# A change to a kernel

A Trainium2 kernel in raw Bass. Each change is traced through the code before it is run; then its result is given, and at the end why.

## The inputs

From the reference program:

~~~python
kernel_name = 'mk_decoder_postln_d1_seqx_r8_56c187'
~~~

The reference program's inputs, by name, type and shape:

~~~text
x: float32 [16, 128, 128]
ctx_1024: float32 [16, 128, 128]
L0_attn_W_Q: float32 [16, 64, 128]
L0_attn_b_Q: float32 [16, 64]
L0_attn_W_K: float32 [16, 64, 128]
L0_attn_b_K: float32 [16, 64]
L0_attn_W_V: float32 [16, 64, 128]
L0_attn_b_V: float32 [16, 64]
L0_attn_W_O: float32 [16, 128, 64]
L0_attn_b_O: float32 [128]
L0_xattn_Wq: float32 [1024, 128]
L0_xattn_bq: float32 [1024]
L0_xattn_Wk: float32 [1024, 128]
L0_xattn_bk: float32 [1024]
L0_xattn_Wv: float32 [1024, 128]
L0_xattn_bv: float32 [1024]
L0_xattn_Wo: float32 [128, 1024]
L0_xattn_bo: float32 [128]
L0_ffn_routing_token: float32 [128]
L0_ffn_light_gamma: float32 [128]
L0_ffn_light_w1: float32 [128, 64]
L0_ffn_light_b1: float32 [64]
L0_ffn_light_w2: float32 [64, 128]
L0_ffn_light_b2: float32 [128]
L0_ffn_heavy_gamma: float32 [128]
L0_ffn_heavy_w1: float32 [128, 512]
L0_ffn_heavy_b1: float32 [512]
L0_ffn_heavy_w2: float32 [512, 128]
L0_ffn_heavy_b2: float32 [128]
~~~

## The kernel

This version passes the check below. Parts that the changes do not touch are left out, as marked.

~~~python
from contextlib import ExitStack
import concourse.bass as bass
from concourse import mybir
B, T, D = 16, 128, 128
H, DH = 16, 64
HD = H * DH
NC = HD // 128
HALF = T // 2
IH, J, K = 2, 4, 8
FH, FL = 512, 64
NF = FH // 128 + 1
GB = 4
BANK = 512
EPS = 1e-5
NG = B // GB
def build(nc, x_nat, x_t, ctx_t, w_qk, w_v, w_o, b_qk, b_v, b_o,
          w2_q, w2_k, w2_v, w2_o, b2_q, b2_k, b2_v, b2_o,
          w_up, g_light, g_heavy, w_down, w_down_light, b_up, bd_light, bd_heavy,
          ident_in, perm_in, mask_in, own_j_in, out):
    fp32 = mybir.dt.float32
    fp32r = mybir.dt.float32r
    ALU = mybir.AluOpType
    ACT = mybir.ActivationFunctionType
    AX = mybir.AxisListType
    ctx = ExitStack()
    with ctx:
        def sb(name, shape, dtype=fp32):
            return ctx.enter_context(nc.sbuf_tensor(name, shape, dtype))
        def sem(name):
            return ctx.enter_context(nc.semaphore(name))
        wqk_hi, wqk_lo = (sb("wqk_" + part, [128, 2 * HD], fp32r) for part in ("hi", "lo"))
        wv_hi, wv_lo = (sb("wv_" + part, [128, HD], fp32r) for part in ("hi", "lo"))
        wk2_hi, wk2_lo = (sb("wk2_" + part, [128, HD], fp32r) for part in ("hi", "lo"))
        wv2_hi, wv2_lo = (sb("wv2_" + part, [128, HD], fp32r) for part in ("hi", "lo"))
        wo = sb("wo", [128, NC * D])
        wq2 = sb("wq2", [128, HD])
        wo2 = sb("wo2", [128, K * D])
        wup = sb("wup", [128, FH + FL])
        wdn = sb("wdn", [128, (NF - 1) * D])
        wdl = sb("wdl", [FL, D])
        bqk = sb("bqk", [128, 2 * NC])
        bv = sb("bv", [128, NC])
        bo_row = sb("bo_row", [128, D])
        bq2 = sb("bq2", [128, NC])
        bk2 = sb("bk2", [128, NC])
        bv2_row = sb("bv2_row", [128, HD])
        bo2_row = sb("bo2_row", [128, D])
# ... lines 48 to 56 left out
        eps = sb("eps", [128, 4])
        xg, xg_hi, xg_lo = sb("xg", [128, GB * T]), sb("xg_hi", [128, GB * T], fp32r), sb("xg_lo", [128, GB * T], fp32r)
        cg, cg_hi, cg_lo = sb("cg", [128, GB * T]), sb("cg_hi", [128, GB * T], fp32r), sb("cg_lo", [128, GB * T], fp32r)
        xres = [sb(f"xres{i}", [T, D]) for i in range(2)]
        qt = sb("qt", [128, NC * GB * T])
        kt = sb("kt", [128, NC * GB * T])
        v = [sb(f"v{i}", [T, HD]) for i in range(2)]
        p = sb("p", [T, H * T])
# ... lines 65 to 67 left out
        pt = sb("pt", [T, H * T])
        ot = sb("ot", [128, NC * T])
        t1 = sb("t1", [T, D])
        st1 = sb("st1", [T, 6])
# ... lines 72 to 79 left out
        v2s = sb("v2s", [T, HD])
        v2 = sb("v2", [128, J * 2 * IH * DH])
        s2 = sb("s2", [128, IH * K * H])
        p2 = sb("p2", [128, IH * K * H])
# ... lines 84 to 93 left out
        x2 = sb("x2", [T, D])
# ... lines 95 to 103 left out
        st3 = sb("st3", [T, GB * 6])
        mv3 = sb("mv3", [T, GB * 2])
        ve3 = sb("ve3", [T, GB])
        rs3 = sb("rs3", [T, GB])
        wqk, wv, wk2, wv2 = pt, p, ot, v2
        ps = ctx.enter_context(nc.psum_tensor("ps", [128, 8 * BANK], fp32))
        def bank(n, cols=BANK, banks=1):
            return ps[:, n * BANK:n * BANK + (banks - 1) * BANK + cols]
        T_BANK = [7, 0, 1, 6]
        V_BANK = [7, 0]
        PV_BANK = [1, 6]
        S_BANK = [7, 0, 1, 6]
        V2, O, PT2, X1T, PV2, Q2, O2, S2 = [2, 3], 4, 5, 2, [3, 4], [5, 2], 3, 4
        BLOCK_BANKS = {"A": [3, 4, 5, 2], "B": [2, 3, 4, 5], "C": [2, 3, 4, 5], "D": [2, 3, 4, 5],
                       "E": [2, 3, 4, 5], "F": [2, 3, 4, 5]}
        def dve_count(group, blk, r):
            return 8 * group + 2 * "ABCD".index(blk) + r + 1
        def k2_dve_count(group, blk, r):
            return 4 * group + 2 * "EF".index(blk) + r + 1
        def k2_act_count(group, blk, r):
            return 4 * group + 2 * "EF".index(blk) + r - 1
        def k2_half(c, h2, ih, src):
            return (kb[64 * ih:64 * ih + 64, :].rearrange("p (b t e g) -> p b t e g", b=GB, e=2, g=H)[:, :, :, ih, 2 * c + h2],
                    src.rearrange("p (b e t) -> p b e t", b=GB, e=2)[64 * h2:64 * h2 + 64, :, ih, :])
        def ot2_half(ih):
            return (ot2[:].rearrange("p (k h e) -> p k h e", k=K, h=H)[:, :, :, ih * J:(ih + 1) * J].rearrange("p k h j -> p j k h"),
                    bank(PV2[ih]).rearrange("p (j k h) -> p j k h", j=J, k=K))
        def act_count(group, blk, r):
            return 8 * group + 2 * "ABCD".index(blk) + r - 1
        H_BANK, X2T_BANK, Y_BANK = [0, 1], 6, 7
        in_xres = [sem(f"in_xres{i}") for i in range(2)]
# ... lines 135 to 154 left out
        x_hi, x_lo, c_hi, c_lo, w_hi, w_lo = (sem(n) for n in ("x_hi", "x_lo", "c_hi", "c_lo", "w_hi", "w_lo"))
        mm_qk, mm_v, mm_s, mm_t, mm_pv, mm_o = (sem(n) for n in ("mm_qk", "mm_v", "mm_s", "mm_t", "mm_pv", "mm_o"))
        mm_x1t, mm_k2, mm_q2, mm_v2, mm_s2 = (sem(n) for n in ("mm_x1t", "mm_k2", "mm_q2", "mm_v2", "mm_s2"))
        mm_pt2, mm_pv2, mm_o2, mm_x2t = (sem(n) for n in ("mm_pt2", "mm_pv2", "mm_o2", "mm_x2t"))
# ... lines 159 to 169 left out
        sum2x_ready, stats2_ready, mv2_ready, ve2_ready, rs2_ready = (
            sem(n) for n in ("sum2x_ready", "stats2_ready", "mv2_ready", "ve2_ready", "rs2_ready"))
        x2_ready, ss_ready, ssm_ready, rn_ready, xn_ready, xnt_ready, x2b_ready = (
            sem(n) for n in ("x2_ready", "ss_ready", "ssm_ready", "rn_ready", "xn_ready", "xnt_ready", "x2b_ready"))
        own_picked, zeroed, half_set, bq_scaled, wup_scaled, bd_summed = (sem(n) for n in ("own_picked", "zeroed", "half_set", "bq_scaled", "wup_scaled", "bd_summed"))
        ht_ready, y_read, stats3_ready, mv3_ready, ve3_ready, rs3_ready, out_ready = (
            sem(n) for n in ("ht_ready", "y_read", "stats3_ready", "mv3_ready", "ve3_ready", "rs3_ready", "out_ready"))
        block = ctx.enter_context(nc.Block())
        FIRST_LOOPED, LAST_LOOPED, LAST = 3, 14, B + 1
        def run_steps(eng, step):
            for s in range(FIRST_LOOPED):
                step(s, s // 2, s // GB, s % GB, s < B, 1 <= s <= B, s >= 2)
            with eng.Fori(0, (LAST_LOOPED + 1 - FIRST_LOOPED) // GB) as i:
                for n in range(FIRST_LOOPED, FIRST_LOOPED + GB):
                    step(GB * i + n, GB // 2 * i + n // 2, i + n // GB, n % GB, True, True, True)
            for s in range(LAST_LOOPED + 1, LAST):
                step(s, s // 2, s // GB, s % GB, s < B, 1 <= s <= B, s >= 2)
        SPLITS = ([(wqk, wqk_hi, wqk_lo, u, in_wqk[u]) for u in range(4)] + [(wv, wv_hi, wv_lo, u, in_wv) for u in range(2)] +
# ... lines 188 to 190 left out
        def _(sp):
# ... lines 192 to 196 left out
            for tile, src, s_in in ((wk2[:], w2_k, in_wk2), (bk2[:], b2_k, in_bqk2), (bq2[:], b2_q, in_bqk2),
# ... lines 198 to 200 left out
                sp.dma_start(tile, src).then_inc(s_in, 16)
            def step(s, h, g, phase, a, bc, d):
                b_par = 1 - phase % 2
                if phase == 3 and not isinstance(s, int):
                    sp.wait_ge(x_lo, g + 1)
                    sp.dma_start(xg[:], x_t[bass.ds(g + 1, 1)].rearrange("g p t -> p (g t)")).then_inc(in_xg, 16)
                    sp.wait_ge(c_lo, g + 1)
                    sp.dma_start(cg[:], ctx_t[bass.ds(g + 1, 1)].rearrange("g p t -> p (g t)")).then_inc(in_cg, 16)
                if a and bc and not (isinstance(s, int) and s == B - 1):
                    sp.wait_ge(sum1_ready, s)
                    sp.dma_start(xres[b_par][:], x_nat[bass.ds(s + 1, 1)].rearrange("b p t -> p (b t)")).then_inc(in_xres[b_par], 16)
                if bc:
                    if d:
                        sp.wait_ge(mm_pv2, 2 * s - 2)
                    else:
                        sp.wait_ge(v2s_ready, 2 * s)
                    for pp in range(2):
                        for j in range(J):
                            for ih in range(IH):
                                first = (ih * K * 2 + pp) * J + j
                                col = ((pp * J + j) * IH + ih) * DH
                                sp.dma_start(v2[:, col:col + DH],
                                             v2s[first:first + (K - 1) * 2 * J + 1:2 * J, :].rearrange("k (g d) -> k g d", g=H)
                                             ).then_inc(v2_moved, 16)
# ... lines 225 to 232 left out
        def _(pool):
# ... lines 234 to 250 left out
            def softmax2(s):
                pool.wait_ge(mx2_ready, s - 1)
                nc.gpsimd.tensor_tensor(s2v, s2v, mx2[:].unsqueeze(2).to_broadcast([128, IH * K, H]),
                                        ALU.subtract).then_inc(sub2_ready, 1)
                pool.wait_ge(inv2_ready, s - 1)
                nc.gpsimd.tensor_tensor(p2[:].rearrange("p (e k g) -> p k e g", e=IH, k=K),
                                        s2[:].rearrange("p (k e g) -> p k e g", k=K, e=IH),
                                        inv2[:].rearrange("p (k e) -> p k e", k=K).unsqueeze(3).to_broadcast([128, K, IH, H]),
                                        ALU.mult).then_inc(p2_ready, 1)
            def rstd2(s):
                pool.wait_ge(mv2_ready, s - 1)
                nc.gpsimd.tensor_tensor(ve2[:], mv2[:, 1:2], eps[:, 0:1], ALU.add).then_inc(ve2_ready, 1)
                pool.wait_ge(ve2_ready, s - 1)
                nc.gpsimd.tensor_tensor(rs2[:], ve2[:], minus_half[:, 0:1], ALU.pow).then_inc(rs2_ready, 1)
            def rms2(s):
                pool.wait_ge(ssm_ready, s - 1)
                nc.gpsimd.tensor_tensor(rn[:], ssm[:], minus_half[:, 0:1], ALU.pow).then_inc(rn_ready, 1)
                nc.gpsimd.tensor_tensor(x2b[:, bass.ds((s - 2) * D, D)], x2[:], bdl_row[:], ALU.add).then_inc(x2b_ready, 1)
            def step(s, h, g, phase, a, bc, d):
                par, b_par = phase % 2, 1 - phase % 2
                if a:
                    pool.wait_ge(in_xres[par], 16 * (h + 1))
                    nc.gpsimd.tensor_tensor(xres[par][:], xres[par][:], bo_row[:], ALU.add).then_inc(xres_ready, 1)
                if d:
                    softmax2(s)
                if bc:
                    pool.wait_ge(mv1_ready, s)
                    nc.gpsimd.tensor_tensor(ve1[:], mv1[:, 1:2], eps[:, 0:1], ALU.add).then_inc(ve1_ready, 1)
# ... lines 279 to 301 left out
                nc.gpsimd.tensor_tensor(rs3[:], ve3[:], minus_half[:], ALU.pow).then_inc(rs3_ready, 1)
        @block.scalar
        def _(act):
            act.dma_start(bqk[:], b_qk).then_inc(in_bqk, 16)
            act.dma_start(xres[0][:], x_nat[0]).then_inc(in_xres[0], 16)
            def split_hi(n):
                tile, hi, _, u, loaded = SPLITS[n]
                act.wait_ge(loaded, 16)
                nc.scalar.activation(hi[:, u * BANK:(u + 1) * BANK], tile[:, u * BANK:(u + 1) * BANK], ACT.Copy).then_inc(w_hi, 1)
            def x_high(group):
                act.wait_ge(in_xg, 16 * group + 16)
                nc.scalar.activation(xg_hi[:], xg[:], ACT.Copy).then_inc(x_hi, 1)
            def c_high(group):
                act.wait_ge(in_cg, 16 * group + 16)
                nc.scalar.activation(cg_hi[:], cg[:], ACT.Copy).then_inc(c_hi, 1)
            def qk_out(group, blk):
                for r in (2, 3):
                    u = 4 * "ABCD".index(blk) + r
                    dst = (qt if u < NC else kt)[:, (u % NC) * GB * T:(u % NC + 1) * GB * T]
                    act.wait_ge(mm_qk, 16 * group + u + 1)
                    nc.scalar.activation(dst, bank(BLOCK_BANKS[blk][r]), ACT.Identity, bias=bqk[:, u:u + 1],
                                         scale=DH ** -0.5 if u < NC else 1.0).then_inc(qk_by_act, 1)
            def k2_out(group, blk):
                for r in (2, 3):
                    c = 4 * "EF".index(blk) + r
                    act.wait_ge(mm_k2, 8 * group + c + 1)
                    for h2 in range(2):
                        for ih in range(IH):
                            dst, src = k2_half(c, h2, ih, bank(BLOCK_BANKS[blk][r]))
                            last = nc.scalar.activation(dst, src, ACT.Identity, bias=bk2[64 * h2:64 * h2 + 64, c:c + 1])
                    last.then_inc(k2_by_act, 1)
            def exp2(s):
                act.wait_ge(sub2_ready, s - 1)
                nc.scalar.activation(s2[:], s2[:], ACT.Exp, scale=DH ** -0.5).then_inc(exp2_ready, 1)
            def regrouped(s):
                act.wait_ge(mm_pv2, 2 * (s - 2) + 1)
                dst, src = ot2_half(0)
                nc.scalar.activation(dst, src, ACT.Copy).then_inc(ot2_by_act, 1)
            def normed_x2(s):
                act.wait_ge(rn_ready, s - 1)
                nc.scalar.activation(xn[:], x2[:], ACT.Copy, scale=rn[:, 0:1]).then_inc(xn_ready, 1)
            def x2_transposed(s, where):
                act.wait_ge(mm_x2t, s - 1)
                nc.scalar.activation(xnt[:, bass.ds((s - 2) * T, T)], bank(where, T), ACT.Copy).then_inc(xnt_ready, 1)
            def step(s, h, g, phase, a, bc, d):
                par, b_par = phase % 2, 1 - phase % 2
                def transposed(u):
                    act.wait_ge(mm_t, 4 * s - 4 + u + 1)
                    nc.scalar.activation(pt[:, u * BANK:(u + 1) * BANK], bank(T_BANK[u]), ACT.Copy).then_inc(pt_ready, 1)
                def exponentials(q):
                    act.wait_ge(max_ready, 4 * s + q + 1)
                    for pos in range(4):
                        hd = 8 * (q // 2) + 2 * pos + q % 2
                        last = nc.scalar.activation(p[:, hd * T:(hd + 1) * T], bank(S_BANK[q])[:, pos * T:(pos + 1) * T], ACT.Exp,
                                                    bias=neg_max[:, hd:hd + 1], accum_out=row_sum[:, hd:hd + 1])
                    last.then_inc(exp_ready, 1)
                static = isinstance(s, int)
                if static and s == 0:
                    x_high(0)
                    split_hi(0)
                    split_hi(1)
                    split_hi(2)
                    act.wait_ge(bq_scaled, 1)
                    qk_out(0, "A")
                    split_hi(3)
                    qk_out(0, "B")
                    split_hi(4)
                    split_hi(5)
                if bc:
                    transposed(0)
                    transposed(1)
                if phase == 0 and a:
                    qk_out(g, "C")
                if bc:
                    transposed(2)
                    transposed(3)
                if d:
                    exp2(s)
                if phase == 0 and a:
                    qk_out(g, "D")
                if phase == 1 and a:
                    k2_out(g, "F")
                if a:
                    for u in range(2):
                        act.wait_ge(mm_v, 2 * s + u + 1)
                        nc.scalar.activation(v[par][:, u * BANK:(u + 1) * BANK], bank(V_BANK[u]), ACT.Copy).then_inc(v_ready, 1)
                if static and s == 0:
                    c_high(0)
                    split_hi(6)
                    split_hi(7)
                if not static or s > 2:
                    normed_x2(s - 1)
                    x2_transposed(s - 1, V_BANK[0])
                if a:
                    exponentials(0)
                if phase == 0 and bc and a:
                    act.wait_ge(mm_v2, 2 * s)
                    c_high(g)
                if bc:
                    act.wait_ge(mm_x1t, s)
                    nc.scalar.activation(x1t[:], bank(X1T, T), ACT.Copy).then_inc(x1t_ready, 1)
                if a:
                    exponentials(1)
                if phase == 3 and not static:
                    act.wait_ge(mm_v, 2 * s + 2)
                    x_high(g + 1)
                if d:
                    regrouped(s)
                if a:
                    exponentials(2)
                    exponentials(3)
                if phase == 3 and not static:
                    qk_out(g + 1, "A")
                if static and s == 0:
                    split_hi(8)
                    split_hi(9)
                if phase == 3 and not static:
                    qk_out(g + 1, "B")
                if phase == 0 and a:
                    if static and s == 0:
# ... lines 422 to 426 left out
            for g in range(B // GB):
                for c in range(NF):
# ... lines 429 to 437 left out
                    if (g, c) == (2, 4):
                        x2_transposed(LAST, X2T_BANK)
                    m = 128 if c < NF - 1 else FL
                    act.wait_ge(mm_h, NF * g + c + 1)
                    nc.scalar.activation(ht[c][0:m, :], bank(H_BANK[(NF * g + c) % 2])[0:m, :], ACT.Gelu,
                                         bias=bup[0:m, c:c + 1]).then_inc(ht_ready, 1)
        @block.vector
        def _(dve):
            dve.wait_ge(in_bqk, 16)
            nc.vector.tensor_scalar(bqk[:, 0:NC], bqk[:, 0:NC], DH ** -0.5, None, ALU.mult).then_inc(bq_scaled, 1)
            dve.wait_ge(bq_scaled, 1)
            s2v = s2[:].rearrange("p (i g) -> p i g", g=H)
            def split_lo(n):
                tile, hi, lo, u, _ = SPLITS[n]
                cols = slice(u * BANK, (u + 1) * BANK)
                dve.wait_ge(w_hi, n + 1)
                nc.vector.tensor_tensor(lo[:, cols], tile[:, cols], hi[:, cols].bitcast(fp32), ALU.subtract).then_inc(w_lo, 1)
            def x_low(group):
                dve.wait_ge(x_hi, group + 1)
                nc.vector.tensor_tensor(xg_lo[:], xg[:], xg_hi[:].bitcast(fp32), ALU.subtract).then_inc(x_lo, 1)
            def c_low(group):
                dve.wait_ge(c_hi, group + 1)
                nc.vector.tensor_tensor(cg_lo[:], cg[:], cg_hi[:].bitcast(fp32), ALU.subtract).then_inc(c_lo, 1)
            def qk_out(group, blk):
                for r in (0, 1):
                    u = 4 * "ABCD".index(blk) + r
                    dst = (qt if u < NC else kt)[:, (u % NC) * GB * T:(u % NC + 1) * GB * T]
                    dve.wait_ge(mm_qk, 16 * group + u + 1)
                    nc.vector.tensor_scalar(dst, bank(BLOCK_BANKS[blk][r]), DH ** -0.5 if u < NC else 1.0, bqk[:, u:u + 1],
                                            ALU.mult, ALU.add).then_inc(qk_by_dve, 1)
            def k2_out(group, blk):
                for r in (0, 1):
                    c = 4 * "EF".index(blk) + r
                    dve.wait_ge(mm_k2, 8 * group + c + 1)
                    for h2 in range(2):
                        for ih in range(IH):
                            dst, src = k2_half(c, h2, ih, bank(BLOCK_BANKS[blk][r]))
                            last = nc.vector.tensor_scalar(dst, src, bk2[64 * h2:64 * h2 + 64, c:c + 1], None, ALU.add)
                    last.then_inc(k2_by_dve, 1)
            def regrouped(s):
                dve.wait_ge(mm_pv2, 2 * (s - 2) + 2)
                dst, src = ot2_half(1)
                nc.vector.tensor_copy(dst, src).then_inc(ot2_by_dve, 1)
            def max2(s):
                dve.wait_ge(s2_ready, s - 1)
                nc.vector.reduce_max(mx2[:], s2v, AX.X).then_inc(mx2_ready, 1)
            def sums2(s):
                dve.wait_ge(exp2_ready, s - 1)
                nc.vector.reduce_sum(sum2[:], s2v, AX.X).then_inc(sum2_ready, 1)
                dve.wait_ge(sum2_ready, s - 1)
                nc.vector.reciprocal(inv2[:], sum2[:]).then_inc(inv2_ready, 1)
            def block_diagonal(s, ih):
                dve.wait_ge(mm_pt2, s - 1)
                o = pb[:, ih * 1024:(ih + 1) * 1024].rearrange("p (q k h) -> p q k h", q=2 * J, k=K)
                i = bank(PT2)[:, ih * 128:(ih + 1) * 128].rearrange("p (q h) -> p q h", h=H)
                nc.vector.tensor_tensor(o, i.unsqueeze(2).to_broadcast([128, 2 * J, K, H]),
                                        mask[:].unsqueeze(1).unsqueeze(3).to_broadcast([128, 2 * J, K, H]),
                                        ALU.mult).then_inc(pb_ready, 1)
            def stats2(s, par):
                dve.wait_ge(mm_o2, s - 1)
                dve.wait_ge(x1b_ready, s - 1)
                nc.vector.tensor_tensor(t2[:], bank(O2, D), x1b[par][:], ALU.add).then_inc(sum2x_ready, 1)
                dve.wait_ge(sum2x_ready, s - 1)
                nc.vector.bn_stats(st2[:], t2[:]).then_inc(stats2_ready, 1)
                dve.wait_ge(bq_scaled, 1)
                dve.wait_ge(stats2_ready, s - 1)
                nc.vector.bn_aggr(mv2[:], st2[:]).then_inc(mv2_ready, 1)
            def x2_out(s):
                dve.wait_ge(rs2_ready, s - 1)
                nc.vector.tensor_scalar(x2[:], t2[:], mv2[:, 0:1], rs2[:, 0:1], ALU.subtract, ALU.mult).then_inc(x2_ready, 1)
                dve.wait_ge(x2_ready, s - 1)
                nc.vector.tensor_tensor_reduce(out=sq[:], in0=x2[:], in1=x2[:], scale=1.0, scalar=0.0,
                                               op0=ALU.mult, op1=ALU.add, accum_out=ss[:, 0:1]).then_inc(ss_ready, 1)
                dve.wait_ge(ss_ready, s - 1)
                nc.vector.tensor_scalar(ssm[:], ss[:], 1e-24, None, ALU.max).then_inc(ssm_ready, 1)
            def step(s, h, g, phase, a, bc, d):
                par, b_par = phase % 2, 1 - phase % 2
                static = isinstance(s, int)
                def q2_out(u):
                    dve.wait_ge(mm_q2, 2 * s - 2 + u + 1)
                    src = bank(Q2[u]).rearrange("p (c e t) -> p c e t", c=4, e=2)
                    for h2 in range(2):
                        rows = slice(64 * h2, 64 * h2 + 64)
                        for ih in range(IH):
                            o = qt2[64 * ih:64 * ih + 64, :].rearrange("p (t h) -> p t h", h=H)[:, :, 8 * u + h2:8 * u + 8:2]
                            last = nc.vector.tensor_tensor(o, src[rows, :, ih, :].rearrange("p c t -> p t c"),
                                                           bq2[rows, 4 * u:4 * u + 4].unsqueeze(1).to_broadcast([64, HALF, 4]), ALU.add)
                    last.then_inc(q2_ready, 1)
                def score_max(q):
                    first = 8 * (q // 2) + q % 2
                    dve.wait_ge(mm_s, 4 * s + q + 1)
                    nc.vector.reduce_max(neg_max[:, first:first + 7:2], bank(S_BANK[q]).rearrange("p (h k) -> p h k", h=4),
                                         AX.X, negate=True).then_inc(max_ready, 1)
                if static and s == 0:
                    x_low(0)
                    split_lo(0)
                    split_lo(1)
                    split_lo(2)
                    qk_out(0, "A")
                    split_lo(3)
                    qk_out(0, "B")
                    split_lo(4)
                    split_lo(5)
                if d:
                    max2(s)
                if phase == 0 and a:
                    qk_out(g, "C")
                if d:
                    sums2(s)
                if phase == 0 and a:
                    qk_out(g, "D")
                if phase == 1 and a:
                    k2_out(g, "F")
                if static and s == 0:
                    c_low(0)
                    split_lo(6)
                    split_lo(7)
                if bc:
                    if static and s == 1:
                        dve.wait_ge(in_bv, 16)
                    for u in range(2):
                        dve.wait_ge(mm_pv, 2 * s - 2 + u + 1)
                        nc.vector.tensor_tensor(ot[:, u * BANK:(u + 1) * BANK].rearrange("p (c t) -> p c t", c=4),
# ... lines 561 to 581 left out
                    block_diagonal(s, 0)
                if a:
                    score_max(0)
                if bc:
                    dve.wait_ge(rs1_ready, s)
                    nc.vector.tensor_scalar(x1[:], t1[:], mv1[:, 0:1], rs1[:, 0:1], ALU.subtract, ALU.mult).then_inc(x1_ready, 1)
                if a:
                    score_max(1)
                if d:
                    block_diagonal(s, 1)
                if a:
                    score_max(2)
                    score_max(3)
                if phase == 3 and not static:
                    x_low(g + 1)
                if phase == 0 and a and bc:
                    c_low(g)
                if bc:
                    if static and s == 1:
                        dve.wait_ge(in_own_j, 16)
                    q2_out(0)
                if d:
                    regrouped(s)
                if a:
                    dve.wait_ge(exp_ready, 4 * s + 2)
                    nc.vector.reciprocal(row_inv[:, 0:8], row_sum[:, 0:8]).then_inc(inv_ready, 1)
                if bc:
                    q2_out(1)
                if phase == 3 and not static:
                    qk_out(g + 1, "A")
                if a:
                    dve.wait_ge(exp_ready, 4 * s + 4)
                    nc.vector.reciprocal(row_inv[:, 8:16], row_sum[:, 8:16]).then_inc(inv_ready, 1)
                if d:
                    stats2(s, par)
                if d:
                    x2_out(s)
                if bc:
                    dve.wait_ge(mm_s2, s)
                    scores = bank(S2, BANK, 2).rearrange("p (k j n) -> p k j n", k=K, j=J)
                    own = s2[:].rearrange("p (k n) -> p k n", k=K)
                    nc.vector.tensor_scalar(own, scores[:, :, 0], own_j[:, 0:1], None, ALU.mult).then_inc(own_picked, 1)
                    for j in range(1, J):
                        dve.wait_ge(own_picked, (J - 1) * s - (J - 1) + j)
                        nc.vector.scalar_tensor_tensor(out=own, in0=scores[:, :, j], scalar=own_j[:, j:j + 1], in1=own,
                                                       op0=ALU.mult, op1=ALU.add).then_inc(own_picked if j < J - 1 else s2_ready, 1)
                if static and s == 0:
                    split_lo(8)
                    split_lo(9)
                    dve.wait_ge(in_bqk2, 32)
                    dve.wait_ge(zeroed, 1)
                if phase == 0 and a:
                    k2_out(g, "E")
                if phase == 3 and not static:
                    qk_out(g + 1, "B")
                if static and s == 1:
                    dve.wait_ge(in_ffn, 8 * 16)
                    nc.vector.tensor_scalar(wup[:, 0:FH], wup[:, 0:FH], gam[:, 1:2], D ** 0.5, ALU.mult, ALU.mult).then_inc(wup_scaled, 1)
                    nc.vector.tensor_scalar(wup[:, FH:FH + FL], wup[:, FH:FH + FL], gam[:, 0:1], D ** 0.5, ALU.mult, ALU.mult).then_inc(wup_scaled, 1)
            run_steps(dve, step)
            def norm3(g):
                t3v = t3.rearrange("p (b d) -> p b d", b=GB)
                dve.wait_ge(x2b_ready, GB * (g + 1))
                dve.wait_ge(mm_y, g + 1)
                if g:
# ... lines 647 to 664 left out
            block_diagonal(LAST, 0)
            block_diagonal(LAST, 1)
            norm3(0)
            regrouped(LAST)
            stats2(LAST, LAST % 2)
            x2_out(LAST)
            norm3(1)
            norm3(2)
            norm3(3)
        @block.tensor
        def _(pe):
            def product3(out_cols, w_hi_cols, w_lo_cols, m_hi, m_lo):
                nc.tensor.matmul(out_cols, w_hi_cols, m_hi, start=True, stop=False)
                nc.tensor.matmul(out_cols, w_hi_cols, m_lo, start=False, stop=False)
                return nc.tensor.matmul(out_cols, w_lo_cols, m_hi, start=False, stop=True)
            def project_qk(group, blk, before):
                for r in range(4):
                    u = 4 * "ABCD".index(blk) + r
                    before(r)
                    cols = slice(u * 128, (u + 1) * 128)
                    product3(bank(BLOCK_BANKS[blk][r]), wqk_hi[:, cols], wqk_lo[:, cols], xg_hi[:], xg_lo[:]).then_inc(mm_qk, 1)
            def project_k2(group, blk, before):
                for r in range(4):
                    c = 4 * "EF".index(blk) + r
                    before(r)
                    cols = slice(c * 128, (c + 1) * 128)
                    product3(bank(BLOCK_BANKS[blk][r]), wk2_hi[:, cols], wk2_lo[:, cols], cg_hi[:], cg_lo[:]).then_inc(mm_k2, 1)
            def transpose_p2(s):
                pe.wait_ge(p2_ready, s - 1)
                for ih in range(IH):
                    last = nc.tensor.transpose(bank(PT2)[:, ih * 128:(ih + 1) * 128], p2[:, ih * 128:(ih + 1) * 128], ident[:])
                last.then_inc(mm_pt2, 1)
            def weighted_v2(s, ih):
                pe.wait_ge(pb_ready, 2 * (s - 2) + ih + 1)
                for n in range(2 * J):
                    j, pp = n // 2, n % 2
                    q = pp * J + j
                    last = nc.tensor.matmul(bank(PV2[ih])[64 * pp:64 * pp + 64, j * 128:(j + 1) * 128],
                                            v2[:, (q * IH + ih) * DH:(q * IH + ih + 1) * DH],
                                            pb[:, (ih * 2 * J + q) * 128:(ih * 2 * J + q + 1) * 128], start=True, stop=True)
                last.then_inc(mm_pv2, 1)
            def project_o2(s):
                pe.wait_ge(ot2_by_act, s - 1)
                pe.wait_ge(ot2_by_dve, s - 1)
                for k in range(K):
                    last = nc.tensor.matmul(bank(O2, D), ot2[:, k * 128:(k + 1) * 128], wo2[:, k * D:(k + 1) * D],
                                            start=k == 0, stop=k == K - 1)
                last.then_inc(mm_o2, 1)
            def transpose_x2(s, where):
                pe.wait_ge(xn_ready, s - 1)
                nc.tensor.transpose(bank(where, T), xn[:], ident[:]).then_inc(mm_x2t, 1)
            def step(s, h, g, phase, a, bc, d):
                par, b_par = phase % 2, 1 - phase % 2
                static = isinstance(s, int)
                late = not static or s > 2
                def read(r, before):
                    group, blk = before
                    if r < 2:
                        pe.wait_ge(qk_by_dve, dve_count(group, blk, r))
                    else:
                        pe.wait_ge(qk_by_act, act_count(group, blk, r))
                def read_k2(r, blk):
                    if r < 2:
                        pe.wait_ge(k2_by_dve, k2_dve_count(g, blk, r))
                    else:
                        pe.wait_ge(k2_by_act, k2_act_count(g, blk, r))
                def ring_wait(r):
                    if phase == 0 and a:
                        read(r, (g, "D"))
                    elif phase == 1 and a:
                        read_k2(r, "F")
                    elif r == 1 and late:
                        pe.wait_ge(sum2x_ready, s - 2)
                    elif r == 2:
                        pe.wait_ge(s2_ready, s - 1)
                def transpose_p(u):
                    if u % 2 == 0:
                        pe.wait_ge(p_ready, 2 * s - 2 + u // 2 + 1)
                    for i in range(4):
                        hd = 4 * u + i
                        last = nc.tensor.transpose(bank(T_BANK[u])[:, i * T:(i + 1) * T], p[:, hd * T:(hd + 1) * T], ident[:])
                    last.then_inc(mm_t, 1)
                if static and s == 0:
                    pe.wait_ge(x_lo, 1)
                    pe.wait_ge(w_lo, WQK_SPLIT[0])
                    project_qk(0, "A", lambda r: None)
                    pe.wait_ge(w_lo, WQK_SPLIT[1])
                    project_qk(0, "B", lambda r: read((r + 3) % 4, (0, "A")))
                    pe.wait_ge(w_lo, WQK_SPLIT[2])
                if static and s == 1:
                    pe.wait_ge(in_ident, 16)
                if bc:
                    transpose_p(0)
                    transpose_p(1)
                if phase == 0 and a:
                    project_qk(g, "C", lambda r: read(r, (g, "B")))
                    if static and s == 0:
                        pe.wait_ge(w_lo, WQK_SPLIT[3])
                if bc:
                    transpose_p(2)
                    transpose_p(3)
                if phase == 0 and a:
                    project_qk(g, "D", lambda r: read(r, (g, "C")))
                if phase == 1 and a:
                    project_k2(g, "F", lambda r: read_k2(r, "E"))
                if a:
                    if static and s == 0:
                        pe.wait_ge(w_lo, WV_SPLIT)
                    if bc:
                        pe.wait_ge(pt_ready, 4 * s - 4 + 2)
                    own = slice(phase * T, (phase + 1) * T)
                    for u in range(2):
                        cols = slice(u * BANK, (u + 1) * BANK)
                        nc.tensor.matmul(bank(V_BANK[u]), xg_lo[:, own], wv_hi[:, cols], start=True, stop=False)
                        nc.tensor.matmul(bank(V_BANK[u]), xg_hi[:, own], wv_hi[:, cols], start=False, stop=False)
                        nc.tensor.matmul(bank(V_BANK[u]), xg_hi[:, own], wv_lo[:, cols], start=False, stop=True).then_inc(mm_v, 1)
                if bc:
                    for u in range(2):
                        pe.wait_ge(pt_ready, 4 * s - 4 + u + 3)
                        if u == 0:
                            pe.wait_ge(v_ready, 2 * s)
                        for i in range(8):
                            hd = 8 * u + i
                            last = nc.tensor.matmul(bank(PV_BANK[u])[64 * (i % 2):64 * (i % 2) + 64, (i // 2) * T:(i // 2 + 1) * T],
                                                    v[b_par][:, hd * DH:(hd + 1) * DH], pt[:, hd * T:(hd + 1) * T], start=True, stop=True)
                        last.then_inc(mm_pv, 1)
                if bc:
                    if static and s == 1:
                        pe.wait_ge(w_lo, WV2_SPLIT)
                    own = slice((phase - 1) % GB * T, ((phase - 1) % GB + 1) * T)
                    for u in range(2):
                        ring_wait(u)
                        cols = slice(u * BANK, (u + 1) * BANK)
                        nc.tensor.matmul(bank(V2[u]), cg_lo[:, own], wv2_hi[:, cols], start=True, stop=False)
                        nc.tensor.matmul(bank(V2[u]), cg_hi[:, own], wv2_hi[:, cols], start=False, stop=False)
                        nc.tensor.matmul(bank(V2[u]), cg_hi[:, own], wv2_lo[:, cols], start=False, stop=True).then_inc(mm_v2, 1)
                    if static and s == 1:
                        pe.wait_ge(in_wo, 16)
# ... lines 803 to 807 left out
                    pe.wait_ge(ot_ready, 2 * s)
                    for c in range(NC):
                        last = nc.tensor.matmul(bank(O, D), ot[:, c * T:(c + 1) * T], wo[:, c * D:(c + 1) * D],
                                                start=c == 0, stop=c == NC - 1)
                    last.then_inc(mm_o, 1)
                if d:
                    ring_wait(3)
                    transpose_p2(s)
                if a and phase == 0:
                    read(1, (g, "D"))
                    read(3, (g, "D"))
                if a:
                    pe.wait_ge(v_ready, 2 * s + 2)
                    if late:
                        pe.wait_ge(xnt_ready, s - 2)
                    for half in range(2):
                        for i in range(8):
                            hd = 8 * half + i
                            rows = slice(64 * (i % 2), 64 * (i % 2) + 64)
                            cols = slice(((hd // 2) * GB + phase) * T, ((hd // 2) * GB + phase + 1) * T)
                            mm = nc.tensor.matmul(bank(S_BANK[2 * half + i % 2])[:, (i // 2) * T:(i // 2 + 1) * T],
                                                  qt[rows, cols], kt[rows, cols], start=True, stop=True)
                            if i >= 6:
                                mm.then_inc(mm_s, 1)
                if bc:
                    if static and s == 1:
                        pe.wait_ge(in_perm, 16)
# ... lines 835 to 837 left out
                def project_q2(u):
                    for c in range(4):
                        last = nc.tensor.matmul(bank(Q2[u])[:, c * T:(c + 1) * T],
                                                wq2[:, (4 * u + c) * 128:(4 * u + c + 1) * 128], x1t[:], start=True, stop=True)
                    last.then_inc(mm_q2, 1)
                if d:
                    pe.wait_ge(v2_moved, 16 * 16 * (s - 1))
                    pe.wait_ge(v2s_ready, 2 * s)
                    weighted_v2(s, 0)
                if bc:
                    if static and s == 1:
                        pe.wait_ge(in_wq2, 16)
# ... lines 850 to 853 left out
                if d:
                    pe.wait_ge(sum1_ready, s)
                    weighted_v2(s, 1)
                if bc:
                    project_q2(1)
                if phase == 3 and not static:
                    pe.wait_ge(x_lo, g + 2)
                    after = [(ot2_by_act, s - 1), (ot2_by_dve, s - 1), (q2_ready, 2 * s - 1), (q2_ready, 2 * s)]
                    project_qk(g + 1, "A", lambda r: pe.wait_ge(*after[r]))
                    read(0, (g + 1, "A"))
                if d:
# ... lines 865 to 882 left out
                    def before_b(r):
                        if r == 0:
                            read(3, (g + 1, "A"))
                        elif r == 1:
                            pe.wait_ge(sum2x_ready, s - 1)
                        else:
                            pe.wait_ge(s2_ready, s)
# ... lines 890 to 894 left out
                    def before_e(r):
                        if static and s == 0:
                            read(r, (0, "D"))
                        elif r == 1:
                            pe.wait_ge(sum2x_ready, s - 1)
                        elif r >= 2:
                            pe.wait_ge(s2_ready, s)
                    project_k2(g, "E", before_e)
            run_steps(pe, step)
            def up(g, c):
                m = 128 if c < NF - 1 else FL
                nc.tensor.matmul(bank(H_BANK[(NF * g + c) % 2])[0:m, :], wup[:, c * 128:c * 128 + m],
                                 xnt[:, g * (GB * T):(g + 1) * (GB * T)], start=True, stop=True).then_inc(mm_h, 1)
            def down(g, c):
                m = 128 if c < NF - 1 else FL
                pe.wait_ge(ht_ready, NF * g + c + 1)
                if c == 0 and g:
                    pe.wait_ge(y_read, g)
                for bb in range(GB):
                    w = wdn[:, c * D:(c + 1) * D] if c < NF - 1 else wdl[:]
                    last = nc.tensor.matmul(bank(Y_BANK)[:, bb * D:(bb + 1) * D], ht[c][0:m, bb * T:(bb + 1) * T], w,
                                            start=c == 0 and bb == 0, stop=c == NF - 1, skip_group_check=True)
                return last
# ... lines 918 to 939 left out
def kernel(x, ctx_1024, L0_attn_W_Q, L0_attn_b_Q, L0_attn_W_K, L0_attn_b_K, L0_attn_W_V, L0_attn_b_V, L0_attn_W_O,
# ... lines 941 to 946 left out
    def a(z):
        return np.ascontiguousarray(np.asarray(z))
    def chunks(z):
        return a(np.asarray(z).reshape(-1, 128).T)
# ... lines 951 to 994 left out
    args = {n: nc.dram_tensor(n, z.shape, mybir.dt.from_np(z.dtype), kind="ExternalInput").ap() for n, z in arrays.items()}
    out = nc.dram_tensor("out", (B, T, D), mybir.dt.float32, kind="ExternalOutput").ap()
# ... lines 997 to 1000 left out
~~~

## The check

Each version is built for the chip and then run in the instruction-level simulator with its race detector on. The run must end, and the outputs must be finite and agree with the reference within bounds. A version can fail by a data race, a semaphore race, a deadlock, NaN or inf, wrong values, a read of memory that it has not written, or a refusal by the build. The simulator fills memory that was never written with NaN and refuses most reads of bytes that still belong to an earlier tile.

## Change 1, to the kernel above

~~~diff
--- before.py
+++ after.py
@@ -116,6 +116,7 @@
         V2, O, PT2, X1T, PV2, Q2, O2, S2 = [2, 3], 4, 5, 2, [3, 4], [5, 2], 3, 4
         BLOCK_BANKS = {"A": [3, 4, 5, 2], "B": [2, 3, 4, 5], "C": [2, 3, 4, 5], "D": [2, 3, 4, 5],
                        "E": [2, 3, 4, 5], "F": [2, 3, 4, 5]}
+        FIRST_BANKS = S_BANK
         def dve_count(group, blk, r):
             return 8 * group + 2 * "ABCD".index(blk) + r + 1
         def k2_dve_count(group, blk, r):
@@ -314,12 +315,13 @@
             def c_high(group):
                 act.wait_ge(in_cg, 16 * group + 16)
                 nc.scalar.activation(cg_hi[:], cg[:], ACT.Copy).then_inc(c_hi, 1)
-            def qk_out(group, blk):
+            def qk_out(group, blk, banks=None):
+                banks = banks or BLOCK_BANKS[blk]
                 for r in (2, 3):
                     u = 4 * "ABCD".index(blk) + r
                     dst = (qt if u < NC else kt)[:, (u % NC) * GB * T:(u % NC + 1) * GB * T]
                     act.wait_ge(mm_qk, 16 * group + u + 1)
-                    nc.scalar.activation(dst, bank(BLOCK_BANKS[blk][r]), ACT.Identity, bias=bqk[:, u:u + 1],
+                    nc.scalar.activation(dst, bank(banks[r]), ACT.Identity, bias=bqk[:, u:u + 1],
                                          scale=DH ** -0.5 if u < NC else 1.0).then_inc(qk_by_act, 1)
             def k2_out(group, blk):
                 for r in (2, 3):
@@ -362,16 +364,17 @@
                     split_hi(1)
                     split_hi(2)
                     act.wait_ge(bq_scaled, 1)
-                    qk_out(0, "A")
+                    qk_out(0, "A", FIRST_BANKS)
                     split_hi(3)
                     qk_out(0, "B")
-                    split_hi(4)
-                    split_hi(5)
                 if bc:
                     transposed(0)
                     transposed(1)
                 if phase == 0 and a:
                     qk_out(g, "C")
+                if static and s == 0:
+                    split_hi(4)
+                    split_hi(5)
                 if bc:
                     transposed(2)
                     transposed(3)
@@ -458,12 +461,13 @@
             def c_low(group):
                 dve.wait_ge(c_hi, group + 1)
                 nc.vector.tensor_tensor(cg_lo[:], cg[:], cg_hi[:].bitcast(fp32), ALU.subtract).then_inc(c_lo, 1)
-            def qk_out(group, blk):
+            def qk_out(group, blk, banks=None):
+                banks = banks or BLOCK_BANKS[blk]
                 for r in (0, 1):
                     u = 4 * "ABCD".index(blk) + r
                     dst = (qt if u < NC else kt)[:, (u % NC) * GB * T:(u % NC + 1) * GB * T]
                     dve.wait_ge(mm_qk, 16 * group + u + 1)
-                    nc.vector.tensor_scalar(dst, bank(BLOCK_BANKS[blk][r]), DH ** -0.5 if u < NC else 1.0, bqk[:, u:u + 1],
+                    nc.vector.tensor_scalar(dst, bank(banks[r]), DH ** -0.5 if u < NC else 1.0, bqk[:, u:u + 1],
                                             ALU.mult, ALU.add).then_inc(qk_by_dve, 1)
             def k2_out(group, blk):
                 for r in (0, 1):
@@ -533,15 +537,16 @@
                     split_lo(0)
                     split_lo(1)
                     split_lo(2)
-                    qk_out(0, "A")
+                    qk_out(0, "A", FIRST_BANKS)
                     split_lo(3)
                     qk_out(0, "B")
-                    split_lo(4)
-                    split_lo(5)
                 if d:
                     max2(s)
                 if phase == 0 and a:
                     qk_out(g, "C")
+                if static and s == 0:
+                    split_lo(4)
+                    split_lo(5)
                 if d:
                     sums2(s)
                 if phase == 0 and a:
@@ -594,8 +599,6 @@
                     score_max(3)
                 if phase == 3 and not static:
                     x_low(g + 1)
-                if phase == 0 and a and bc:
-                    c_low(g)
                 if bc:
                     if static and s == 1:
                         dve.wait_ge(in_own_j, 16)
@@ -607,6 +610,8 @@
                     nc.vector.reciprocal(row_inv[:, 0:8], row_sum[:, 0:8]).then_inc(inv_ready, 1)
                 if bc:
                     q2_out(1)
+                if phase == 0 and a and bc:
+                    c_low(g)
                 if phase == 3 and not static:
                     qk_out(g + 1, "A")
                 if a:
@@ -625,6 +630,8 @@
                         dve.wait_ge(own_picked, (J - 1) * s - (J - 1) + j)
                         nc.vector.scalar_tensor_tensor(out=own, in0=scores[:, :, j], scalar=own_j[:, j:j + 1], in1=own,
                                                        op0=ALU.mult, op1=ALU.add).then_inc(own_picked if j < J - 1 else s2_ready, 1)
+                if d:
+                    x2_out(s)
                 if static and s == 0:
                     split_lo(8)
                     split_lo(9)
@@ -677,12 +684,12 @@
                 nc.tensor.matmul(out_cols, w_hi_cols, m_hi, start=True, stop=False)
                 nc.tensor.matmul(out_cols, w_hi_cols, m_lo, start=False, stop=False)
                 return nc.tensor.matmul(out_cols, w_lo_cols, m_hi, start=False, stop=True)
-            def project_qk(group, blk, before):
+            def project_qk(group, blk, before, banks=None):
                 for r in range(4):
                     u = 4 * "ABCD".index(blk) + r
                     before(r)
                     cols = slice(u * 128, (u + 1) * 128)
-                    product3(bank(BLOCK_BANKS[blk][r]), wqk_hi[:, cols], wqk_lo[:, cols], xg_hi[:], xg_lo[:]).then_inc(mm_qk, 1)
+                    product3(bank((banks or BLOCK_BANKS[blk])[r]), wqk_hi[:, cols], wqk_lo[:, cols], xg_hi[:], xg_lo[:]).then_inc(mm_qk, 1)
             def project_k2(group, blk, before):
                 for r in range(4):
                     c = 4 * "EF".index(blk) + r
@@ -747,9 +754,9 @@
                 if static and s == 0:
                     pe.wait_ge(x_lo, 1)
                     pe.wait_ge(w_lo, WQK_SPLIT[0])
-                    project_qk(0, "A", lambda r: None)
+                    project_qk(0, "A", lambda r: None, FIRST_BANKS)
                     pe.wait_ge(w_lo, WQK_SPLIT[1])
-                    project_qk(0, "B", lambda r: read((r + 3) % 4, (0, "A")))
+                    project_qk(0, "B", lambda r: None)
                     pe.wait_ge(w_lo, WQK_SPLIT[2])
                 if static and s == 1:
                     pe.wait_ge(in_ident, 16)
~~~

### Trace

1. Hunks in diff order.
 - New name `FIRST_BANKS = S_BANK`, that is [7, 0, 1, 6].
 - ACT `qk_out` takes `banks`. At s == 0 block A reads `FIRST_BANKS`, and `split_hi(4)`, `split_hi(5)` move after block C.
 - DVE `qk_out` takes `banks`, with the same moves of `split_lo(4)`, `split_lo(5)`.
 - DVE `c_low(g)` moves from after `score_max(3)`/`x_low` to after `q2_out(1)`. It touches `cg_lo` and `c_lo`.
 - DVE gains `if d: x2_out(s)` after the `s2_ready` loop. It touches x2, sq, ss, ssm, `x2_ready`, `ss_ready`, `ssm_ready`. No hunk removes an `x2_out` line.
 - PE `project_qk` takes `banks`. Block A of group 0 uses `FIRST_BANKS`, and block B's `before` becomes `lambda r: None`.

2. Block A at s = 0: does each reader use the bank its producer wrote? PE writes u = 0..3 to banks 7, 0, 1, 6. DVE reads r = 0, 1 from `bank(banks[r])`, banks 7 and 0. ACT reads r = 2, 3 from banks 1 and 6. All three pass `FIRST_BANKS`, and the drains wait on `mm_qk` 1..4. Later groups call `qk_out(g + 1, "A")` and `project_qk(g + 1, "A", ...)` without the argument, so both sides use [3, 4, 5, 2]. Producer and reader agree.

3. Can block B go unguarded? It writes banks 2, 3, 4, 5 at s = 0, and nothing printed used those banks before. Block A sits in the other four, so B needs no drain of A. Block C then waits `read(r, (g, "B"))`: `dve_count(0, "B", r)` is 3 and 4, and `act_count(0, "B", r)` for r = 2, 3 is 2+2-1 = 3 and 2+3-1 = 4. Those counts match two increments per block per engine, so C finds B drained. No conflict there.

4. Who next uses banks 7, 0, 1, 6? The V projection writes `V_BANK` 7 and 0 at s = 0, after block D. D waits for C's counts, 5 and 6 on `qk_by_dve` and on `qk_by_act`, and each engine drained A earlier with counts 1 and 2. The score matmuls, which use 7, 0, 1, 6, come later still. The reuse is ordered by `project_qk(g, "D", lambda r: read(r, (g, "C")))`.

5. Moved splits 4 and 5 (wv). Could PE and the splitters block each other? PE issues C after `w_lo` reaches `WQK_SPLIT[2]` and D after `WQK_SPLIT[3]`. Those constants are left out. Splits 0..3 are the four `wqk` pieces and `split_lo(3)` still precedes `qk_out(0, "B")`, so four increments exist before C is drained. `WV_SPLIT` is waited after D is issued, while ACT and DVE need only C's matmuls before splits 4 and 5. No cycle is visible.
 The tile `wv` is `p`, overwritten by `exponentials(0)`. That waits `max_ready`, which follows `mm_s`, which follows the V matmuls gated on `WV_SPLIT`. With that constant unseen, nothing further is claimed.

6. Moved `c_low(g)`, at s = 4, 8, 12. It waits `c_hi` ≥ g + 1, and ACT's `c_high(g)` waits `mm_v2` ≥ 2s, so the old `cg_lo` readers among the V2 matmuls are done. Now `q2_out(1)` comes first and waits `mm_q2` ≥ 2s. PE issues `project_q2(1)` well before `project_k2(g, "E", ...)`, the next user of `cg_lo`. The printed lines show no cycle. PE's own wait on `c_lo` lies in a left-out part.

7. The added `x2_out(s)`. Does it replace the old call or double it? The old text reads `if d: stats2(s, par)`, `if d: x2_out(s)`, `if bc: dve.wait_ge(mm_s2, s)`. By line numbers the preceding hunk ends at old line 612 (`if a:`) and the next starts at old line 625 (the `own_picked` wait). The old `x2_out(s)` falls at about 618, between them and untouched. It therefore runs twice in every step with d true.

8. The semaphores by hand at s = 2, the first d step. First call: waits `rs2_ready` ≥ 1; writes x2, `x2_ready` = 1; wait `x2_ready` ≥ 1; the reduce writes ss, `ss_ready` = 1; wait ≥ 1; the max writes ssm, `ssm_ready` = 1. That chain is sound.
 Second call, same s: `rs2_ready` ≥ 1 already holds. The write of x2 would raise `x2_ready` to 2, but `dve.wait_ge(x2_ready, s - 1)` asks only for 1, already met. `tensor_tensor_reduce` then reads x2 right behind the write of x2 with no effective wait. Likewise `ss_ready` ≥ 1 is already met, so the max reads `ss` directly after the reduce wrote it.
 Is that harmless because both are on the Vector engine? No: the Trainium skill's Vector page states that the drain between DVE instructions does not make a same-engine read-after-write safe. These are unordered pairs on x2 and on ss.

9. Cross-engine side of the same call. After the first `ssm_ready` = 1, GpSimd's `rms2` may start: it reads `ssm` for rn and reads `x2[:]` for x2b. ACT's `normed_x2` waits only `rn_ready` and reads `x2[:]`. The second call rewrites x2, ss and ssm. Its waits are `rs2_ready`, `x2_ready` and `ss_ready`, none of which GpSimd's `rms2` or ACT's read raises. The DVE waits between the two calls are `mm_s2` ≥ s and `own_picked`. The place where `rms2` is called is partly left out, and PE's path to `mm_s2` is partly left out. Still, no printed line makes the second x2 write wait for x2b's read or for xn's read.

10. Trip s = 3. The counters enter at 2. `rms2` waits `ssm_ready` ≥ 2, already met by step 2's second call. It can therefore read ssm and x2 before step 3 produces them, while DVE writes them. DVE's own first call at s = 3 waits `x2_ready` ≥ 2, also already met. In a middle trip, s = 9, the counters enter at 14 while the waits ask for 8. At `LAST` = 17 they enter at 30 while the waits ask for 16. From s = 3 on, the waits on all three semaphores order nothing. Stale values could follow as well, as a later consequence.

11. Is it a semaphore race or a hang? All increments of `x2_ready`, `ss_ready` and `ssm_ready` come from one engine in queue order, so no competing incrementers appear. Extra counts release waits early and never hold one back, so no deadlock comes from this. Legality: the added instructions repeat forms already in the code.

12. Weighing. The bank move, the split moves and the `c_low` move show no fault in the printed lines. The duplicated `x2_out(s)` leaves a write and a read of x2 unordered already at s = 2 on every schedule, since the wait is numerically satisfied beforehand, and it adds the cross-engine overwrite of x2 and ssm. Wrong values would come only after that. The forecast is a data race, first on x2 in the second call of step 2.

Verdict before the run: it fails with a data race (chance of passing: 3 in 100).

### Result

The version failed with a data race.

~~~text
RaceCondition: Single-core race (core 0)
WRITE(x2) without proper synchronization with prior op READ(x2) which is Pool instruction #41, but this WRITE is only synchronized with Pool instructions through #39.
Prior Instruction I-367 :  PL TensorTensor out=[dt.float32@x2b_set:[[2048, 128], [1, 128]]] in=[dt.float32@x2_set:[[128, 128], [1, 128]], dt.float32@bdl_row_set:[[128, 128], [1, 128]]] op=AluOpType.add  update:S[x2b_ready]++1
Current Instruction I-1477 : DVE TensorScalarPtr wait:S[rs2_ready]>=1 out=[dt.float32@x2_set:[[128, 128], [1, 128]]] in=[dt.float32@t2_set:[[128, 128], [1, 128]], dt.float32@mv2_set:[[2, 128], [1, 1]], dt.float32@rs2_set:[[1, 128], [1, 1]]] op0=AluOpType.subtract reverse0=False op1=AluOpType.mult reverse1=False apply_transpose=False is_tensor_scalar_addr=False is_scalar_tensor_tensor=False is_tensor_tensor_scan=False negate_second_output=False  update:S[x2_ready]++1
~~~

## Trying a fix

Steps 7 and 9 found this fault. I-1477 is the second x2_out at s = 2, with `rs2_ready` >= 1; I-367, Pool #41, is the x2b add in `rms2`. The write is synchronized only through Pool #39. Keeping only the later call completes the move.

~~~diff
--- before.py
+++ after.py
@@ -620,6 +620,4 @@
                 if d:
                     stats2(s, par)
-                if d:
-                    x2_out(s)
                 if bc:
                     dve.wait_ge(mm_s2, s)
~~~

One call per step restores `x2_ready`, `ss_ready` and `ssm_ready` to s - 1, so each wait again counts its own producer. The remaining call still precedes the next `stats2`, so t2 keeps its order. The new risk is a deadlock: x2_out now follows the wait on `mm_s2`, and part of the GpSimd and PE order is left out. The scores likely need nothing behind `rms2`, so a pass is expected. Chance of passing: 90 in 100.

The patched version passed the check.

The run confirms that one `x2_out(s)` per step clears the check and that its later place brings no deadlock in the simulator; the patched version was not run on a chip. The patch cures the fault: it removes the duplicated writes and waits on nothing new. It keeps every part of the change and gives up only the earlier place of the call. The forecast's "likely need nothing behind `rms2`" was a guess at left-out lines.

## Why change 1 failed

A rewrite of a tile needs an order, here a wait, that places it after the reads of its previous value on other engines. Before the change the next `rs2` pow supplied it: that pow follows the previous `x2b` add in Pool's queue. A second call in the same step finds that wait already met.

A chip would be harmed, by the code, though not in the named pair: that rewrite repeats the same inputs. The doubled counts leave the `x2_ready` wait already met from s = 3.

The trace in hindsight. The forecast was right. Step 7 decided it: the old call stands "untouched", so `x2_out(s)` runs twice. Step 9 reached the reported pair: no printed line "makes the second x2 write wait for x2b's read".

Step 12 puts the DVE write and reduce first and says the duplicate "adds the cross-engine overwrite"; the message instead names the Pool read against the DVE write, which the code meets before that reduce. The run does not test the DVE pair of step 8.

Recounted: 14 at s = 9 and 30 at 17 hold.

Step 9 found the call of `rms2` partly left out; the result shows that its read and the second write are unordered. Step 5 rests on unseen split constants.

To carry over. When a diff adds a call at a new place, check that the old call is removed. If both stay, recount every semaphore the helper raises, and look for readers on other engines that the first call releases before the second call writes again.
